# A change to a kernel

A Trainium2 kernel in Tile for eight cores. Each change is traced through the code before it is run; then its result is given, and at the end why.

## The reference

~~~python
import numpy as np
import jax
import jax.numpy as jnp
def _softmax(x, axis=-1):
    return jax.nn.softmax(x, axis=axis)
def _gelu(x):
    return jax.nn.gelu(x, approximate=True)
def _silu(x):
    return jax.nn.silu(x)
def _sigmoid(x):
    return jax.nn.sigmoid(x)
def _layernorm(x, axis=-1, eps=1e-05):
    m = jnp.mean(x, axis=axis, keepdims=True)
    v = jnp.var(x, axis=axis, keepdims=True)
    return (x - m) / jnp.sqrt(v + eps)
def _scatter_add(tgt, idx, src, axis=0):
    return tgt.at[idx].add(src)
def _segment_sum(src, seg, n):
    return jax.ops.segment_sum(src, seg, n)
kernel_name = 'mk_macaron_d1_jaxref_r8_6863ba'
def setup_float32(seed: int=0):
    np.random.seed(seed)
    _w = jnp.asarray
    def _L0_attn_setup():
        import jax, jax.numpy as jnp
        import numpy as np
        D_MODEL, H, DK, DV = (128, 16, 64, 64)
        key = jax.random.key(0)
        ks = jax.random.split(key, 9)
        s = lambda fan_in: 1.0 / np.sqrt(fan_in)
        return {'x': jax.random.normal(ks[0], (2, 256, D_MODEL), dtype=jnp.float32), 'Wq': jax.random.uniform(ks[1], (D_MODEL, H * DK), jnp.float32, -s(D_MODEL), s(D_MODEL)), 'bq': jax.random.uniform(ks[2], (H * DK,), jnp.float32, -s(D_MODEL), s(D_MODEL)), 'Wk': jax.random.uniform(ks[3], (D_MODEL, DK), jnp.float32, -s(D_MODEL), s(D_MODEL)), 'bk': jax.random.uniform(ks[4], (DK,), jnp.float32, -s(D_MODEL), s(D_MODEL)), 'Wv': jax.random.uniform(ks[5], (D_MODEL, DV), jnp.float32, -s(D_MODEL), s(D_MODEL)), 'bv': jax.random.uniform(ks[6], (DV,), jnp.float32, -s(D_MODEL), s(D_MODEL)), 'Wo': jax.random.uniform(ks[7], (H * DV, D_MODEL), jnp.float32, -s(H * DV), s(H * DV)), 'bo': jax.random.uniform(ks[8], (D_MODEL,), jnp.float32, -s(H * DV), s(H * DV))}
    _L0_attn_in = _L0_attn_setup()
    def _L0_ffn_setup():
        import jax, jax.numpy as jnp
        import numpy as np
        K = 2
        key = jax.random.key(0)
        ks = jax.random.split(key, 9)
        B, S, D, O, E = (4, 128, 128, 128, 8)
        sc = 0.02
        return {'x': jax.random.normal(ks[0], (B, S, D), dtype=jnp.float32), 'gate_w': jax.random.normal(ks[1], (D, E), dtype=jnp.float32) * sc, 'gate_b': jax.random.normal(ks[2], (E,), dtype=jnp.float32) * sc, 'w1': jax.random.normal(ks[3], (E, D, O), dtype=jnp.float32) * sc, 'b1': jax.random.normal(ks[4], (E, O), dtype=jnp.float32) * sc, 'w2': jax.random.normal(ks[5], (E, O, O), dtype=jnp.float32) * sc, 'b2': jax.random.normal(ks[6], (E, O), dtype=jnp.float32) * sc, 'w3': jax.random.normal(ks[7], (E, O, O), dtype=jnp.float32) * sc, 'b3': jax.random.normal(ks[8], (E, O), dtype=jnp.float32) * sc}
    _L0_ffn_in = _L0_ffn_setup()
    _d = {'L0_attn_x': _L0_attn_in['x'], 'L0_attn_Wq': _L0_attn_in['Wq'], 'L0_attn_bq': _L0_attn_in['bq'], 'L0_attn_Wk': _L0_attn_in['Wk'], 'L0_attn_bk': _L0_attn_in['bk'], 'L0_attn_Wv': _L0_attn_in['Wv'], 'L0_attn_bv': _L0_attn_in['bv'], 'L0_attn_Wo': _L0_attn_in['Wo'], 'L0_attn_bo': _L0_attn_in['bo'], 'L0_ffn_gate_w': _L0_ffn_in['gate_w'], 'L0_ffn_gate_b': _L0_ffn_in['gate_b'], 'L0_ffn_w1': _L0_ffn_in['w1'], 'L0_ffn_b1': _L0_ffn_in['b1'], 'L0_ffn_w2': _L0_ffn_in['w2'], 'L0_ffn_b2': _L0_ffn_in['b2'], 'L0_ffn_w3': _L0_ffn_in['w3'], 'L0_ffn_b3': _L0_ffn_in['b3']}
    _x0 = _d['L0_attn_x']
    _d['L0_attn_x'] = jax.random.normal(jax.random.fold_in(jax.random.key(0), 1), (8, 512, 128), dtype=_x0.dtype)
    del _x0
    return _d
def reference_float32(L0_attn_x, L0_attn_Wq, L0_attn_bq, L0_attn_Wk, L0_attn_bk, L0_attn_Wv, L0_attn_bv, L0_attn_Wo, L0_attn_bo, L0_ffn_gate_w, L0_ffn_gate_b, L0_ffn_w1, L0_ffn_b1, L0_ffn_w2, L0_ffn_b2, L0_ffn_w3, L0_ffn_b3):
    def _L0_attn_ref(x, Wq, bq, Wk, bk, Wv, bv, Wo, bo):
        import jax, jax.numpy as jnp
        import numpy as np
        D_MODEL, H, DK, DV = (128, 16, 64, 64)
        B, S, _ = x.shape
        q = (x @ Wq + bq).reshape(B, S, H, DK)
        k = x @ Wk + bk
        v = x @ Wv + bv
        scores = jnp.einsum('bshd,btd->bhst', q, k) / np.sqrt(DK).astype(x.dtype)
        w = jax.nn.softmax(scores, axis=-1)
        out = jnp.einsum('bhst,btd->bshd', w, v).reshape(B, S, H * DV)
        return out @ Wo + bo
    def _L0_ffn_ref(x, gate_w, gate_b, w1, b1, w2, b2, w3, b3):
        import jax, jax.numpy as jnp
        import numpy as np
        K = 2
        E = gate_w.shape[-1]
        logits = jnp.einsum('bsd,de->bse', x, gate_w) + gate_b
        probs = jax.nn.softmax(logits, axis=1)
        vals, idx = jax.lax.top_k(probs, K)
        h = jax.nn.relu(jnp.einsum('bsd,edo->ebso', x, w1) + b1[:, None, None, :])
        h = jax.nn.relu(jnp.einsum('ebso,eop->ebsp', h, w2) + b2[:, None, None, :])
        y = jax.nn.relu(jnp.einsum('ebso,eop->ebsp', h, w3) + b3[:, None, None, :])
        onehot = jax.nn.one_hot(idx, E, dtype=x.dtype)
        w_tok = jnp.einsum('bske,bsk->bse', onehot, vals)
        ind = onehot.max(axis=2)
        v = jnp.einsum('ebso,bse->eo', y, w_tok)
        out = jnp.einsum('bse,eo->bso', ind, v)
        return out
    x = L0_attn_x
    x = x + 0.5 * _L0_ffn_ref(_layernorm(x, axis=-1), L0_ffn_gate_w, L0_ffn_gate_b, L0_ffn_w1, L0_ffn_b1, L0_ffn_w2, L0_ffn_b2, L0_ffn_w3, L0_ffn_b3)
    x = x + _L0_attn_ref(_layernorm(x, axis=-1), L0_attn_Wq, L0_attn_bq, L0_attn_Wk, L0_attn_bk, L0_attn_Wv, L0_attn_bv, L0_attn_Wo, L0_attn_bo)
    x = x + 0.5 * _L0_ffn_ref(_layernorm(x, axis=-1), L0_ffn_gate_w, L0_ffn_gate_b, L0_ffn_w1, L0_ffn_b1, L0_ffn_w2, L0_ffn_b2, L0_ffn_w3, L0_ffn_b3)
    return x
_drawn_inputs = setup_float32
def setup_float32(seed=0):
    import zlib
    import numpy as np
    out = dict(_drawn_inputs(seed))
    spreads = {}
    factors = {'L0_attn_Wq': 4.941,
     'L0_attn_bq': 8.0,
     'L0_attn_Wk': 5.005,
     'L0_attn_bk': 64.0,
     'L0_attn_Wv': 2.986,
     'L0_attn_bo': 9.178,
     'L0_ffn_gate_b': 64.0,
     'L0_ffn_w1': 8.0,
     'L0_ffn_b1': 8.0,
     'L0_ffn_w2': 8.0,
     'L0_ffn_b2': 8.0,
     'L0_ffn_w3': 4.378,
     'L0_attn_bv': 4.343}
    for name, (base, spread) in spreads.items():
        noise = np.random.default_rng([zlib.crc32(name.encode()), seed]).standard_normal(out[name].shape)
        drawn = base * np.exp(spread * noise) if base else spread * noise
        out[name] = jnp.asarray(drawn.astype(out[name].dtype))
    for name, factor in factors.items():
        out[name] = (out[name] * factor).astype(out[name].dtype)
    return out
def setup_inputs():
    return {k: jnp.asarray(v).astype(jnp.bfloat16) for k, v in setup_float32(0).items()}
def reference(**inputs):
    out = reference_float32(**{k: v.astype(jnp.float32) for k, v in inputs.items()})
    return jax.tree.map(lambda v: v.astype(jnp.bfloat16), out)
~~~

## The kernel

This version passes the check below.

~~~python
from concourse import bass, mybir
ACT = mybir.ActivationFunctionType
ALU = mybir.AluOpType
AX = mybir.AxisListType
ENG = mybir.EngineType
F32 = mybir.dt.float32
BF = mybir.dt.bfloat16
F16 = mybir.dt.float16
ALL = [list(range(8))]
def input_shard_spec():
    return {"L0_attn_x": (("core_a", "core_b", "hbm"), None, None)}
def kernel(tc, ins, outs):
    nc = tc.nc
    out = outs[0]
    I = ins
    with tc.sbuf_pool(name="const", bufs=1) as cst, tc.sbuf_pool(name="work", bufs=1) as wk, tc.sbuf_pool(name="rot", bufs=2) as rot:
        ve = {n: cst.tile([128 if n == "a" else 64, 128], BF, name=f"ve{n}") for n in "ac"}
        xall = cst.tile([128, 8, 512], BF, name="xall")
        iall = cst.tile([64, 8, 512], BF, name="iall")
        nc.scalar.preload_act_table_set("natural_log_exp_and_others")
        with tc.collective(replica_groups=ALL, shared_outs=[ve["a"][:], ve["c"][:], xall[:], iall[:]], sems=4) as cc, \
                tc.manual_schedule(engines={ENG.PE, ENG.Activation, ENG.DVE, ENG.Pool}):
            body(tc, nc, I, out, cst, wk, rot, cc, ve, xall, iall)
def body(tc, nc, I, out, cst, wk, rot, cc, ve, xall, iall):
    sem = dict(zip("acxi", cc.sems))
    x = cst.tile([128, 4, 128], BF, name="x")
    nc.sync.dma_start(x[:], I["L0_attn_x"].rearrange("b (p j) d -> p (b j) d", j=4))
    rows = cst.tile([128, 128], BF, name="rows")
    nc.vector.memset(rows[:], 0.0)
    w1 = cst.tile([128, 8, 128], BF, name="w1")
    w2 = cst.tile([128, 8, 128], BF, name="w2")
    w3 = cst.tile([128, 8, 128], BF, name="w3")
    gw = cst.tile([128, 8], BF, name="gw")
    nb3 = cst.tile([128, 8, 128], BF, name="nb3")
    b3r = cst.tile([8, 128], BF, name="b3r")
    bvp = cst.tile([128, 64], BF, name="bvp")
    bop = cst.tile([128, 128], BF, name="bop")
    wk2 = cst.tile([128, 2, 64], BF, name="wk2")
    wv = cst.tile([128, 64], BF, name="wv")
    wq = cst.tile([128, 1024], BF, name="wq")
    wo = cst.tile([128, 8, 128], BF, name="wo")
    nc.sync.dma_start(rows[0:8, :], I["L0_ffn_b1"][:, :])
    nc.sync.dma_start(rows[8:16, :], I["L0_ffn_b2"][:, :])
    nc.sync.dma_start(w1[:], I["L0_ffn_w1"].rearrange("e d o -> d e o"))
    nc.sync.dma_start(rows[16:24, :], I["L0_attn_bq"].rearrange("(r c) -> r c", c=128))
    nc.sync.dma_start(rows[24:32, :], I["L0_ffn_b3"][:, :])
    nc.sync.dma_start(gw[:], I["L0_ffn_gate_w"][:, :])
    nc.sync.dma_start(w2[:], I["L0_ffn_w2"].rearrange("e d o -> d e o"))
    nc.sync.dma_start(nb3[:].rearrange("p e o -> p (e o)"), I["L0_ffn_b3"].rearrange("(a e) o -> a (e o)", a=1).to_broadcast([128, 1024]))
    nc.sync.dma_start(w3[:], I["L0_ffn_w3"].rearrange("e d o -> d e o"))
    nc.sync.dma_start(b3r[:], I["L0_ffn_b3"][:, :])
    nc.sync.dma_start(wk2[:, 0, :], I["L0_attn_Wk"][:, :])
    nc.sync.dma_start(wk2[:, 1, :], I["L0_attn_Wk"][:, :])
    nc.sync.dma_start(wv[:], I["L0_attn_Wv"][:, :])
    nc.sync.dma_start(wq[:], I["L0_attn_Wq"][:, :])
    nc.sync.dma_start(wo[:], I["L0_attn_Wo"].rearrange("(c p) o -> p c o", p=128))
    warm = cst.tile([128, 512], BF, name="warm")
    nc.vector.memset(warm[:], 0.0)
    eps = cst.tile([128, 1], F32, name="eps")
    nc.vector.memset(eps[:], 1e-5)
    mhalf = cst.tile([128, 1], F32, name="mhalf")
    nc.gpsimd.memset(mhalf[:], -0.5)
    onec = cst.tile([128, 1], BF, name="onec")
    nc.vector.memset(onec[:], 1.0)
    id32 = cst.tile([128, 128], F32, name="id32")
    nc.gpsimd.memset(id32[:], 1.0)
    nc.gpsimd.affine_select(out=id32[:], in_=id32[:], compare_op=ALU.is_equal, fill=0.0, base=0, pattern=[[-1, 128]], channel_multiplier=1)
    row0 = cst.tile([128, 128], BF, name="row0")
    nc.gpsimd.memset(row0[:], 0.0)
    nc.gpsimd.memset(row0[0:1, :], 1.0)
    nc.gpsimd.memset(bvp[:], 0.0)
    nc.gpsimd.memset(bop[:], 0.0)
    nc.sync.dma_start(bvp[0:1, :], I["L0_attn_bv"].rearrange("(a e) -> a e", a=1))
    nc.sync.dma_start(bop[0:1, :], I["L0_attn_bo"].rearrange("(a e) -> a e", a=1))
    id16 = cst.tile([128, 128], F16, name="id16")
    nc.vector.tensor_copy(id16[:], id32[:])
    idb = cst.tile([128, 128], BF, name="idb")
    nc.vector.tensor_copy(idb[:], id32[:])
    kT = wk.tile([128, 512], F16, name="kT")
    va = wk.tile([128, 4, 65], F16, name="va")
    nc.vector.memset(va[:, :, 64:65], 1.0)
    biasT = cst.tile([128, 24], F32, name="biasT")
    one32 = cst.tile([128, 128], F32, name="one32")
    nc.gpsimd.memset(one32[:], 1.0)
    idm = cst.tile([8, 2, 8], F32, name="idm")
    nc.gpsimd.memset(idm[:], 0.0)
    nc.gpsimd.tensor_copy(idm[:, 0, 0:7], id32[0:8, 0:7])
    nc.gpsimd.tensor_copy(idm[:, 1, 0:6], id32[0:8, 0:6])
    b3f = cst.tile([8, 128], F32, name="b3f")
    class LN:
        def __init__(s, nm):
            s.st = wk.tile([128, 4, 6], F32, name=f"st{nm}")
            s.mv = wk.tile([128, 4, 2], F32, name=f"mv{nm}")
            s.rs = wk.tile([128, 4], F32, name=f"rstd{nm}")
            s.nm = wk.tile([128, 4], F32, name=f"nmean{nm}")
        def bst(s, src, j):
            nc.vector.bn_stats(s.st[:, j, :], src)
        def bag(s, j):
            nc.vector.bn_aggr(s.mv[:, j, :], s.st[:, j, :])
        def stats(s, src, j):
            s.bst(src, j)
            s.bag(j)
        def rstd(s, lo, hi):
            js = slice(lo, hi)
            nc.scalar.activation(s.rs[:, js], s.mv[:, js, 1], ACT.Ln, bias=eps[:])
            nc.scalar.activation(s.rs[:, js], s.rs[:, js], ACT.Exp, scale=-0.5)
        def rstd_pool(s, lo, hi):
            nc.vector.tensor_scalar(s.rs[:, lo:hi], s.mv[:, lo:hi, 1], 1e-5, None, ALU.add)
            nc.gpsimd.tensor_tensor(s.rs[:, lo:hi], s.rs[:, lo:hi], mhalf[:].to_broadcast([128, hi - lo]), ALU.pow)
        def negm(s, lo, hi, eng=nc.vector):
            eng.tensor_scalar(s.nm[:, lo:hi], s.mv[:, lo:hi, 0], -1.0, None, ALU.mult)
        def norm(s, dst, src, j):
            nc.vector.tensor_scalar(dst, src, s.mv[:, j, 0:1], s.rs[:, j:j + 1], ALU.subtract, ALU.mult)
        def norm_pool(s, dst, src, j):
            nc.gpsimd.tensor_scalar(dst, src, s.nm[:, j:j + 1], s.rs[:, j:j + 1], ALU.add, ALU.mult)
    xn = wk.tile([128, 4, 128], F32, name="xn")
    hi = wk.tile([128, 4, 128], F16, name="hi")
    lo = wk.tile([128, 4, 128], F16, name="lo")
    hT = wk.tile([128, 512], F16, name="hT")
    lT = wk.tile([128, 512], F16, name="lT")
    h1 = wk.tile([128, 8, 512], BF, name="h1")
    h2 = wk.tile([128, 8, 512], BF, name="h2")
    y = wk.tile([128, 8, 512], BF, name="y")
    iTs = {n: wk.tile([128 if n == "a" else 64, 512], BF, name=f"iT{n}") for n in "ac"}
    def dummies(t, k, n=512):
        for _ in range(k):
            nc.tensor.matmul(t[:, 0:n], warm[:, 0:128], warm[:, 0:n], start=True, stop=True)
    def ffn(nm, pa, pb):
        iT = iTs[nm]
        R = 16 if nm == "a" else 8
        vp = pa.tile([128, 8], F32, name="vp")
        G = {}
        shifted = set(range(8))
        def layer12(e, layer, eng):
            ps = pb.tile([128, 512], F32, name="psa" if eng == "a" else "psd", bufs=3 if eng == "a" else 2)
            w, s_, dst = (w1, None, h1) if layer == 0 else (w2, h1, h2)
            nc.tensor.matmul(ps[:], w[:, e, :], hT[:] if layer == 0 else s_[:, e, :], start=True, stop=True)
            b = biasT[:, layer * 8 + e:layer * 8 + e + 1]
            if eng == "a":
                nc.scalar.activation(dst[:, e, :], ps[:], ACT.Relu, bias=b)
            else:
                nc.vector.tensor_scalar(dst[:, e, :], ps[:], b, 0.0, ALU.add, ALU.max)
        def layer3(e, eng="v"):
            if eng == "a":
                ps = pb.tile([128, 4, 128], F32, name="psa", bufs=3)
                nc.tensor.matmul(ps[:], idb[:, 24 + e:25 + e].to_broadcast([128, 128]), rows[:].unsqueeze(1).to_broadcast([128, 4, 128]), start=True, stop=True)
                for j in range(4):
                    nc.tensor.matmul(ps[:, j, :], h2[:, e, j * 128:(j + 1) * 128], w3[:, e, :], start=False, stop=True, skip_group_check=True)
                nc.scalar.activation(y[:, e, :].rearrange("p (j o) -> p j o", j=4), ps[:], ACT.Relu)
                shifted.discard(e)
                return
            ps = pb.tile([128, 4, 128], F32, name="psd", bufs=2)
            for j in range(4):
                nc.tensor.matmul(ps[:, j, :], h2[:, e, j * 128:(j + 1) * 128], w3[:, e, :], start=True, stop=True)
            nc.vector.scalar_tensor_tensor(y[:, e, :].rearrange("p (j o) -> p j o", j=4), nb3[:, e, :].unsqueeze(1).to_broadcast([128, 4, 128]), -1.0, ps[:], ALU.mult, ALU.max)
        def vmm(e):
            for j in range(4):
                nc.tensor.matmul(vp[:, e:e + 1], y[:, e, j * 128:(j + 1) * 128], G["wh"][:, j, e:e + 1], start=(e == 0 and j == 0), stop=True, skip_group_check=True)
        def gate1():
            nc.gpsimd.tensor_tensor(lo[:], xn[:], hi[:], ALU.subtract)
        def gate2(cp=nc.vector.tensor_copy):
            tp2 = pa.tile([128, 512], F16, name="tp")
            for j in range(4):
                nc.tensor.transpose(tp2[:, j * 128:(j + 1) * 128], lo[:, j, :], id16[:])
            cp(lT[:], tp2[:])
        def logits():
            pt = pa.tile([128, 4, 8], F32, name="lg")
            for j in range(4):
                nc.tensor.matmul(pt[:, j, :], hT[:, j * 128:(j + 1) * 128], gw[:], start=j == 0, stop=True, skip_group_check=True)
            for j in range(4):
                nc.tensor.matmul(pt[:, j, :], lT[:, j * 128:(j + 1) * 128], gw[:], start=False, stop=True, skip_group_check=True)
            mx = wk.tile([128, 8], F32, name="mx")
            nc.vector.tensor_reduce(mx[:], pt[:].rearrange("p j e -> p e j"), axis=AX.X, op=ALU.max)
            G["pt"], G["mx"] = pt, mx
        def gmax():
            mt = pa.tile([8, 128], F32, name="tp")
            nc.tensor.transpose(mt[:], G["mx"][:], id32[:])
            nmx = wk.tile([8, 1], F32, name="nmx")
            nc.vector.tensor_reduce(nmx[:], mt[:], axis=AX.X, op=ALU.max, negate=True)
            dg = wk.tile([8, 8], F32, name="dg")
            nc.vector.tensor_scalar(dg[:], id32[0:8, 0:8], nmx[:], None, ALU.mult)
            G["dg"] = dg
        def gexp():
            pt = G["pt"]
            nc.tensor.matmul(pt[:], one32[0:8, :], G["dg"][:].unsqueeze(1).to_broadcast([8, 4, 8]), start=False, stop=True, skip_group_check=True)
            pu = wk.tile([128, 4, 8], F32, name="pu")
            nc.scalar.activation(pu[:], pt[:], ACT.Exp)
            G["pu"] = pu
        def gsum0():
            pj = wk.tile([128, 8], F32, name="pj")
            nc.vector.tensor_reduce(pj[:], G["pu"][:].rearrange("p j e -> p e j"), axis=AX.X, op=ALU.add)
            G["pj"] = pj
        def gsum():
            sp = pa.tile([128, 8], F32, name="tp")
            nc.tensor.matmul(sp[:], one32[:], G["pj"][:], start=True, stop=True)
            rs = wk.tile([128, 8], F32, name="rsum")
            nc.vector.reciprocal(rs[:], sp[:])
            pe = wk.tile([128, 4, 8], F32, name="pe")
            nc.vector.tensor_tensor(pe[:], G["pu"][:], rs[:].unsqueeze(1).to_broadcast([128, 4, 8]), ALU.mult)
            G["pe"] = pe
        def gate4b():
            pe = G["pe"]
            t8 = wk.tile([128, 4, 8], F32, name="t8")
            for j in range(4):
                nc.vector.max(t8[:, j, :], pe[:, j, :])
            ind = wk.tile([128, 4, 8], BF, name="ind")
            nc.vector.tensor_tensor(ind[:], pe[:], t8[:, :, 1:2].to_broadcast([128, 4, 8]), ALU.is_ge)
            wh = wk.tile([128, 4, 8], BF, name="wh")
            nc.vector.scalar_tensor_tensor(wh[:], pe[:], 0.5, ind[:], ALU.mult, ALU.mult)
            indr = wk.tile([128, 4, R, 8], BF, name="indr")
            for j in range(4):
                nc.gpsimd.tensor_copy(indr[:, j], ind[:, j, :].unsqueeze(1).to_broadcast([128, R, 8]))
            G["indr"], G["wh"] = indr, wh
        def gate5():
            ip = pa.tile([8 * R, 512], BF, name="tp")
            for j in range(4):
                nc.tensor.transpose(ip[:, j * 128:(j + 1) * 128], G["indr"][:, j].rearrange("p a b -> p (a b)"), idb[:])
            nc.vector.tensor_copy(iT[:], ip[:])
            if nm == "c":
                cc.remote_dma_broadcast_einops(iall[:], iT[:], remote_sem=sem["i"], repeat="R p f -> S p R f")
        def wsum0():
            wsp = pa.tile([8, 1], F32, name="tp")
            for j in range(4):
                nc.tensor.matmul(wsp[:], G["wh"][:, j, :], onec[:], start=j == 0, stop=j == 3)
            dw = wk.tile([8, 8], F32, name="dw")
            nc.vector.tensor_scalar(dw[:], idm[:, nm == "c"], wsp[:], None, ALU.mult)
            G["dw"] = dw
        def wsum():
            nc.tensor.matmul(vp[:], b3f[:], G["dw"][:], start=False, stop=True, skip_group_check=True)
        A, B, C = (lambda e, g="a": layer12(e, 0, g)), (lambda e, g="a": layer12(e, 1, g)), layer3
        if nm == "a":
            gate1()
            A(0), A(1, "v"), A(2), B(0)
            gate2()
            A(3, "v"), B(1), A(4)
            nc.gpsimd.tensor_copy(b3f[:], b3r[:])
            logits()
            B(2), C(0)
            gmax()
            A(5), C(1), B(3)
            gexp()
            A(6)
            gsum0()
            C(2), B(4)
            gsum()
            gate4b()
            A(7), C(3), B(5), C(4), B(6), B(7)
            wsum0()
            C(5), C(7, "a"), C(6)
            vmm(0), vmm(1), vmm(2), vmm(3), vmm(4)
            wsum()
            pd = pa.tile([128, 512], F32, name="lg")
            dummies(pd, 2)
            vmm(5), vmm(7), vmm(6)
            assert shifted == set(range(7))
        else:
            B(0)
            logits()
            B(1)
            gmax()
            B(2), C(0)
            gexp()
            B(3)
            gsum0()
            C(1)
            gsum()
            B(4), C(2)
            gate4b()
            B(5), C(3), B(6), B(7), C(4)
            wsum0()
            C(6, "a"), C(5), C(7, "a")
            gate5()
            vmm(0), vmm(1), vmm(2), vmm(3), vmm(4), vmm(6)
            wsum()
            vmm(5), vmm(7)
            pd = None
            assert shifted == set(range(6))
        vs = wk.tile([128, 8], F32, name="vs")
        nc.vector.tensor_copy(vs[:], vp[:])
        if pd is not None:
            dummies(pd, 2)
        vt = pa.tile([8, 128], F32, name="tp")
        nc.tensor.transpose(vt[:], vs[:], id32[:])
        vh = wk.tile([8, 128], BF, name=f"vh{nm}")
        vl = wk.tile([8, 128], BF, name="vl") if nm == "a" else None
        pat = "R p f -> S (R p) f"
        nc.vector.tensor_copy(vh[:], vt[:])
        i1 = cc.remote_dma_broadcast_einops(ve[nm][0:64, :], vh[:], remote_sem=sem[nm], repeat=pat)
        if nm == "a":
            nc.vector.tensor_tensor(vl[:], vt[:], vh[:], ALU.subtract)
            i1 += cc.remote_dma_broadcast_einops(ve[nm][64:128, :], vl[:], remote_sem=sem[nm], repeat=pat)
            gate5()
        return i1
    with tc.psum_pool(name="pa1", bufs=1, reuse_waits="tile") as pa, tc.psum_pool(name="pb1", bufs=4, reuse_waits="tile") as pb:
        wps = pa.tile([128, 512], F32, name="vp")
        dummies(wps, 9)
        bt = pa.tile([128, 24], BF, name="lg")
        L = LN("a")
        L.bst(x[:, 0, :], 0)
        L.bst(x[:, 1, :], 1)
        L.bag(0)
        L.bst(x[:, 2, :], 2)
        L.bag(1)
        L.rstd(0, 2)
        L.bst(x[:, 3, :], 3)
        L.bag(2)
        L.negm(0, 2, nc.gpsimd)
        L.bag(3)
        L.rstd(2, 4)
        L.negm(2, 4, nc.gpsimd)
        tps = [pb.tile([128, 256], F16, name="psa", bufs=3) for _ in range(2)]
        for j in range(4):
            L.norm(hi[:, j, :], x[:, j, :], j)
            L.norm_pool(xn[:, j, :], x[:, j, :], j)
            nc.tensor.transpose(tps[j // 2][:, (j % 2) * 128:(j % 2) * 128 + 128], hi[:, j, :], id16[:])
            if j == 1:
                nc.scalar.copy(hT[:, 0:256], tps[0][:])
        nc.tensor.transpose(bt[:], rows[0:24, :], idb[0:24, 0:24])
        nc.vector.tensor_copy(hT[:, 256:512], tps[1][:])
        nc.vector.tensor_copy(biasT[:], bt[:])
        dummies(wps, 2)
        inc_a = ffn("a", pa, pb)
        dummies(pa.tile([128, 512], F32, name="lg"), 4)
    LC = LN("c")
    x1 = wk.tile([128, 4, 128], F32, name="x1")
    x2 = wk.tile([128, 4, 128], F32, name="x2")
    with tc.psum_pool(name="pav", bufs=1, reuse_waits="tile") as pav, tc.psum_pool(name="psc", bufs=3, reuse_waits="tile") as psc, \
            tc.psum_pool(name="pm", bufs=1, reuse_waits="tile") as pm:
        acc = pav.tile([128, 4, 128], F32, name="av")
        accf = acc[:].rearrange("p a b -> p (a b)")
        nc.tensor.matmul(accf, idb[:], x[:].rearrange("p a b -> p (a b)"), start=True, stop=True)
        cc.wait_inc(sem["a"], inc_a, acquire=[ve["a"][:]])
        for j in range(4):
            nc.tensor.matmul(acc[:, j, :], iTs["a"][:, j * 128:(j + 1) * 128], ve["a"][:], start=False, stop=True, skip_group_check=True)
        L = LN("b")
        xa = wk.tile([128, 4, 128], F16, name="xa")
        xaT = wk.tile([128, 512], F16, name="xaT")
        steps = [(j, g) for j in range(4) for g in range(2)]
        n = len(steps)
        rcall = wk.tile([128, 16, 4], F32, name="rcall")
        qTs, wts, avs, ons, oTs = {}, {}, {}, {}, {}
        def qproj(i):
            j, g = steps[i]
            qp = pm.tile([128, 4, 128], F32, name="m")
            for u in range(4):
                pr = g * 4 + u
                nc.tensor.matmul(qp[:, u, :], wq[:, pr * 128:(pr + 1) * 128], xaT[:, j * 128:(j + 1) * 128], start=True, stop=True)
            qT = rot.tile([128, 4, 128], F16, name="qT")
            nc.vector.tensor_tensor(qT[:], qp[:], biasT[:, 16 + g * 4:20 + g * 4].unsqueeze(2).to_broadcast([128, 4, 128]), ALU.add)
            qTs[i] = [qT]
        def qproj0(qb):
            qps = (pm.tile([128, 2, 128], F32, name="m")[:], qb)
            for h in range(2):
                nc.tensor.matmul(qps[h], rows[:], idb[:, 16 + 2 * h:18 + 2 * h].unsqueeze(2).to_broadcast([128, 2, 128]), start=True, stop=True)
            yield
            for u in range(4):
                nc.tensor.matmul(qps[u // 2][:, u % 2, :], wq[:, u * 128:(u + 1) * 128], xaT[:, 0:128], start=False, stop=True, skip_group_check=True)
            qTs[0] = [wk.tile([128, 2, 128], F16, name=f"qT0{h}") for h in range(2)]
            nc.vector.tensor_copy(qTs[0][0][:], qps[0])
            nc.scalar.copy(qTs[0][1][:], qps[1])
            yield
        def scores(i, c, sc=None):
            if c == 0:
                wts[i] = rot.tile([128, 4, 2, 4, 128], BF, name="wt_att")
            if sc is None:
                sc = psc.tile([128, 2, 512], F32, name="sc")
            for ab in range(2):
                pr_ = slice(ab * 64, ab * 64 + 64)
                w = 512 // len(qTs[i])
                for h, qT in enumerate(qTs[i]):
                    nc.tensor.matmul(sc[:, ab, h * w:(h + 1) * w], kT[pr_, c * 128:(c + 1) * 128], qT[pr_].rearrange("p a b -> p (a b)"), start=True, stop=True)
            nc.scalar.activation(wts[i][:, c].rearrange("p a h s -> p (a h s)"), sc[:].rearrange("p a s -> p (a s)"), ACT.Exp, scale=0.125)
        def av_mm(i, ab):
            avs[i, ab] = av = pav.tile([128, 4, 65], F32, name="av")
            for u in range(4):
                for c in range(4):
                    nc.tensor.matmul(av[:, u, :], wts[i][:, c, ab, u, :], va[:, c, :], start=c == 0, stop=c == 3)
        def av_part(i, ab, cs):
            av = avs[i, ab]
            for c in cs:
                for u in range(4):
                    nc.tensor.matmul(av[:, u, :], wts[i][:, c, ab, u, :], va[:, c, :], start=c == 0 and u == 0, stop=True, skip_group_check=True)
        def norm(i, ab):
            if ab == 0:
                ons[i] = rot.tile([128, 4, 2, 64], F16, name="on")
            av = avs[i, ab]
            rc = rcall[:, i * 2 + ab, :]
            nc.vector.reciprocal(rc, av[:, :, 64])
            nc.vector.tensor_tensor(ons[i][:, :, ab, :], av[:, :, 0:64], rc.unsqueeze(2).to_broadcast([128, 4, 64]), ALU.mult)
        def otr(i, ot):
            for u in range(4):
                nc.tensor.transpose(ot[:, u, :], ons[i][:, u].rearrange("p a d -> p (a d)"), id16[:])
            oT = rot.tile([128, 4, 128], F16, name="oT")
            nc.vector.tensor_copy(oT[:], ot[:])
            oTs[i] = oT
        def womm(i, wp, first=True):
            g = steps[i][1]
            for u in range(4):
                nc.tensor.matmul(wp[:], oTs[i][:, u, :], wo[:, g * 4 + u, :], start=first and u == 0, stop=True, skip_group_check=True)
        def addx(i, wp, r):
            j = steps[i][0]
            nc.vector.tensor_tensor(x2[:, j, :], wp[:], r[:, j, :], ALU.add)
        mt16 = lambda: pm.tile([128, 4, 128], F16, name="m")
        mt32 = lambda: pm.tile([128, 128], F32, name="m")
        wk2f = wk2[:].rearrange("p a b -> p (a b)")
        kps = psc.tile([128, 2, 512], F32, name="sc")[:, 0]
        dma_ = psc.tile([128, 2, 512], F32, name="sc")
        dm = psc.tile([128, 2, 512], F32, name="sc")
        def tile_in(j, eng):
            tpa = dma_[:, j, 0:64].bitcast(F16)
            nc.tensor.transpose(tpa, xa[:, j, :], id16[:])
            eng(xaT[:, j * 128:(j + 1) * 128], tpa)
        def kproj(j0, j1, eng):
            kp = kps[:, j0 * 128:j1 * 128]
            nc.tensor.matmul(kp, wk2f, xaT[:, j0 * 128:j1 * 128], start=True, stop=True)
            eng(kT[:, j0 * 128:j1 * 128], kp)
        def vproj():
            vps = pm.tile([128, 4, 64], F32, name="m")
            nc.tensor.matmul(vps[:], row0[:], bvp[:].unsqueeze(1).to_broadcast([128, 4, 64]), start=True, stop=True)
            for c in range(4):
                nc.tensor.matmul(vps[:, c, :], xaT[:, c * 128:(c + 1) * 128], wv[:], start=False, stop=True, skip_group_check=True)
            nc.vector.tensor_copy(va[:, :, 0:64], vps[:])
        q0 = qproj0(dm[:, 1, 0:256].rearrange("p (a b) -> p a b", a=2))
        next(q0)
        dummies(dm[:, 0, :], 4)
        ca, cv = nc.scalar.copy, nc.vector.tensor_copy
        L.stats(acc[:, 0, :], 0)
        L.rstd(0, 1)
        L.bst(acc[:, 1, :], 1)
        L.bst(acc[:, 2, :], 2)
        L.bag(1)
        L.bst(acc[:, 3, :], 3)
        L.bag(2)
        L.norm(xa[:, 0, :], acc[:, 0, :], 0)
        L.bag(3)
        L.rstd(1, 4)
        tile_in(0, cv)
        L.norm(xa[:, 1, :], acc[:, 1, :], 1)
        dummies(dm[:, 0, :], 1)
        kproj(0, 1, ca)
        next(q0)
        L.norm(xa[:, 2, :], acc[:, 2, :], 2)
        tile_in(1, ca)
        L.norm(xa[:, 3, :], acc[:, 3, :], 3)
        kproj(1, 2, ca)
        scores(0, 0, dma_)
        tpb = pm.tile([128, 256], F16, name="m")
        for j in (2, 3):
            nc.tensor.transpose(tpb[:, j * 128 - 256:j * 128 - 128], xa[:, j, :], id16[:])
        cv(xaT[:, 256:512], tpb[:])
        scores(0, 1, dm)
        kproj(2, 4, cv)
        qproj(1)
        scores(0, 2)
        scores(0, 3)
        nc.tensor.matmul(accf, row0[:], bop[:].unsqueeze(1).to_broadcast([128, 4, 128]), start=False, stop=True, skip_group_check=True)
        nc.vector.tensor_copy(x1[:], acc[:])
        vproj()
        def wo_add(i):
            wp = mt32()
            womm(i, wp)
            j, g = steps[i]
            addx(i, wp, x2 if g else x1)
            if g:
                LC.stats(x2[:, j, :], j)
        for i in range(1, n):
            scores(i, 0)
            scores(i, 1)
            if i >= 3:
                wo_add(i - 3)
            if i + 2 == n:
                LC.negm(0, 2)
                LC.rstd_pool(0, 2)
            av_mm(i - 1, 0)
            norm(i - 1, 0)
            if i + 1 < n:
                qproj(i + 1)
            else:
                otr(i - 2, mt16())
            if i + 2 == n:
                for j in range(2):
                    LC.norm(hi[:, j, :], x2[:, j, :], j)
                    LC.norm_pool(xn[:, j, :], x2[:, j, :], j)
            scores(i, 2)
            if i + 1 == n:
                wo_add(i - 2)
                LC.negm(2, 3)
                LC.rstd_pool(2, 3)
            scores(i, 3)
            av_mm(i - 1, 1)
            norm(i - 1, 1)
            if i >= 2 and i + 1 < n:
                otr(i - 2, mt16())
        i = n - 1
        t1 = psc.tile([128, 2, 512], F32, name="sc")
        for ab in range(2):
            avs[i, ab] = t1[:, ab, 0:260].rearrange("p (u d) -> p u d", u=4)
        for ab in range(2):
            av_part(i, ab, (0, 1, 2))
        t2 = psc.tile([128, 2, 512], F32, name="sc")
        tp = t2[:, 0, 0:256].bitcast(F16)
        fps_ = t2[0:1, 1, 0:64]
        wp3 = t1[:, 1, 300:428]
        for j in range(2):
            nc.tensor.transpose(tp[:, j * 128:(j + 1) * 128], hi[:, j, :], id16[:])
        for ab in range(2):
            av_part(i, ab, (3,))
        LC.norm(hi[:, 2, :], x2[:, 2, :], 2)
        LC.norm_pool(xn[:, 2, :], x2[:, 2, :], 2)
        nc.gpsimd.tensor_tensor(lo[:, 0:3], xn[:, 0:3], hi[:, 0:3], ALU.subtract)
        ot = mt16()
        for u in range(4):
            nc.tensor.transpose(ot[:, u, :], ons[i - 1][:, u].rearrange("p a d -> p (a d)"), id16[:])
        oTs[i - 1] = rot.tile([128, 4, 128], F16, name="oT")
        nc.scalar.copy(oTs[i - 1][:], ot[:])
        nc.tensor.transpose(tp[:, 256:384], hi[:, 2, :], id16[:])
        nc.scalar.copy(hT[:, 0:384], tp[:, 0:384])
        lb = [pav.tile([128, 384], F32, name="av"), psc.tile([128, 384], F32, name="sc")]
        def early(e, ps, eng="a", dmy=0):
            ps = ps[:]
            for _ in range(dmy):
                nc.tensor.matmul(ps, warm[:, 0:128], warm[:, 0:384], start=True, stop=True)
            nc.tensor.matmul(ps, w1[:, e, :], hT[:, 0:384], start=True, stop=True)
            if eng == "a":
                nc.scalar.activation(h1[:, e, 0:384], ps, ACT.Relu, bias=biasT[:, e:e + 1])
            else:
                nc.vector.tensor_scalar(h1[:, e, 0:384], ps, biasT[:, e:e + 1], 0.0, ALU.add, ALU.max)
        ons[i] = rot.tile([128, 4, 2, 64], F16, name="on")
        rc = rcall[:, i * 2:i * 2 + 2, :]
        av2 = t1[:, :, 0:260].rearrange("p a (u d) -> p a u d", u=4)
        nc.vector.reciprocal(rc, av2[:, :, :, 64])
        nc.vector.tensor_tensor(ons[i][:].rearrange("p u a d -> p a u d"), av2[:, :, :, 0:64], rc.unsqueeze(3).to_broadcast([128, 2, 4, 64]), ALU.mult)
        okt = wk.tile([128, 64], F32, name="okt")
        okb = wk.tile([128, 64], BF, name="okb")
        okd = wk.tile([1, 64], F32, name="okd")
        flag = wk.tile([1, 1], F32, name="flag")
        rcf = rcall[:].rearrange("p a b -> p (a b)")
        nc.vector.tensor_scalar(okt[:], rcf, 1e30, None, ALU.is_le)
        nc.vector.scalar_tensor_tensor(okb[:], rcf, 1e-26, okt[:], ALU.is_ge, ALU.mult)
        dummies(lb[0], 1, 384)
        otr(i, mt16())
        womm(i - 1, wp3)
        early(0, lb[0])
        early(1, lb[1])
        nc.tensor.matmul(fps_, onec[:], okb[:], start=True, stop=True)
        nc.scalar.activation(okd[:], fps_, ACT.Copy, accum_out=flag[:])
        womm(i, wp3, False)
        early(2, lb[0])
        addx(i, wp3, x1)
        LC.stats(x2[:, 3, :], 3)
        LC.negm(3, 4)
        LC.rstd_pool(3, 4)
        early(3, lb[1], dmy=1)
        all_ok = 0x46000000
        fv = nc.values_load(flag[0:1, 0:1].bitcast(mybir.dt.int32), min_val=0, max_val=all_ok)
        with tc.If(fv != all_ok):
            qf = wk.tile([128, 128], F16, name="qf")
            bqs = wk.tile([128, 1], F32, name="bqs")
            nm = wk.tile([128, 1], F32, name="nm")
            wf = wk.tile([128, 512], BF, name="wf")
            wT = wk.tile([128, 4, 128], BF, name="wT")
            rf = wk.tile([128, 1], F32, name="rf")
            sg = t1[:, 0, :]
            wtp = t1[:, 1, 0:256].bitcast(BF)
            xt = wk.tile([128, 128], F16, name="xt")
            xr = wk.tile([128, 1, 128], F32, name="xr")
            wqs = wk.tile([128, 128], BF, name="wqs")
            wos = wk.tile([128, 128], BF, name="wos")
            onf = wk.tile([128, 2, 64], F16, name="onf")
            oTf = wk.tile([128, 128], F16, name="oTf")
            with tc.For_i(0, 4, 1) as jr:
                nc.vector.tensor_copy(xt[:], xaT[:, bass.ds(jr * 128, 128)])
                nc.vector.tensor_copy(xr[:], x1[:, bass.ds(jr, 1), :])
                with tc.For_i(0, 8, 1) as pr:
                    nc.vector.tensor_copy(wqs[:], wq[:, bass.ds(pr * 128, 128)])
                    nc.vector.tensor_copy(wos[:].rearrange("p (a b) -> p a b", a=1), wo[:, bass.ds(pr, 1), :])
                    nc.vector.tensor_copy(bqs[:], biasT[:, bass.ds(pr + 16, 1)])
                    qp = pm.tile([128, 128], F32, name="m")
                    nc.tensor.matmul(qp[:], wqs[:], xt[:], start=True, stop=True)
                    nc.vector.tensor_scalar(qf[:], qp[:], bqs[:], None, ALU.add)
                    for ab in range(2):
                        pr_ = slice(ab * 64, ab * 64 + 64)
                        nc.tensor.matmul(sg, qf[pr_, :], kT[pr_, :], start=True, stop=True)
                        nc.vector.tensor_reduce(nm[:], sg, axis=AX.X, op=ALU.max, negate=True)
                        nc.vector.tensor_scalar(nm[:], nm[:], 0.125, None, ALU.mult)
                        nc.scalar.activation(wf[:], sg, ACT.Exp, bias=nm[:], scale=0.125)
                        for c in range(4):
                            nc.tensor.transpose(wtp[:, c * 128:(c + 1) * 128], wf[:, c * 128:(c + 1) * 128], idb[:])
                        nc.vector.tensor_copy(wT[:].rearrange("p a b -> p (a b)"), wtp)
                        avf = t2[:, 0, 0:65]
                        for c in range(4):
                            nc.tensor.matmul(avf, wT[:, c, :], va[:, c, :], start=c == 0, stop=c == 3)
                        nc.vector.reciprocal(rf[:], avf[:, 64:65])
                        nc.vector.tensor_scalar(onf[:, ab, :], avf[:, 0:64], rf[:], None, ALU.mult)
                    ot = pm.tile([128, 128], F16, name="m")
                    nc.tensor.transpose(ot[:], onf[:].rearrange("p a d -> p (a d)"), id16[:])
                    nc.vector.tensor_copy(oTf[:], ot[:])
                    wp = mt32()
                    nc.tensor.matmul(wp[:], oTf[:], wos[:], start=True, stop=True)
                    nc.vector.tensor_tensor(xr[:, 0, :], wp[:], xr[:, 0, :], ALU.add)
                nc.vector.tensor_copy(x2[:, bass.ds(jr, 1), :], xr[:])
            for j in range(4):
                LC.stats(x2[:, j, :], j)
            LC.negm(0, 4)
            LC.rstd_pool(0, 4)
            for j in range(3):
                LC.norm(hi[:, j, :], x2[:, j, :], j)
                LC.norm_pool(xn[:, j, :], x2[:, j, :], j)
            nc.gpsimd.tensor_tensor(lo[:, 0:3], xn[:, 0:3], hi[:, 0:3], ALU.subtract)
            for j in range(3):
                nc.tensor.transpose(wtp[:, j * 128:(j + 1) * 128].bitcast(F16), hi[:, j, :], id16[:])
            nc.vector.tensor_copy(hT[:, 0:384], wtp[:, 0:384].bitcast(F16))
            for e in range(4):
                early(e, lb[e % 2])
        LC.norm(hi[:, 3, :], x2[:, 3, :], 3)
        LC.norm_pool(xn[:, 3, :], x2[:, 3, :], 3)
        nc.gpsimd.tensor_tensor(lo[:, 3], xn[:, 3], hi[:, 3], ALU.subtract)
        t1 = psc.tile([128, 4, 128], F32, name="sc")
        t2 = psc.tile([128, 2, 512], F32, name="sc")
        l3 = (t2[:, 0, :].rearrange("p (a b) -> p a b", a=4), t1[:])
        tp3 = t2[:, 1, 0:64].bitcast(F16)
        early(4, pm.tile([128, 384], F32, name="m"))
        nc.tensor.transpose(tp3, hi[:, 3, :], id16[:])
        nc.vector.tensor_copy(hT[:, 384:512], tp3)
        for h in range(2):
            nc.tensor.matmul(l3[h], rows[:], idb[:, 4 * h:4 * h + 4].unsqueeze(2).to_broadcast([128, 4, 128]), start=True, stop=True)
        early(5, lb[0])
        early(6, lb[1], "v")
        for e in range(8):
            nc.tensor.matmul(l3[e // 4][:, e % 4, :], w1[:, e, :], hT[:, 384:512], start=False, stop=True, skip_group_check=True)
        nc.scalar.activation(h1[:, 0:4, 384:512], l3[0], ACT.Relu)
        nc.scalar.activation(h1[:, 4:8, 384:512], l3[1], ACT.Relu)
        lot = pav.tile([128, 512], F16, name="av")
        for j in range(4):
            nc.tensor.transpose(lot[:, j * 128:(j + 1) * 128], lo[:, j, :], id16[:])
        nc.vector.tensor_copy(lT[:], lot[:])
        early(7, pm.tile([128, 384], F32, name="m"), "v")
    with tc.psum_pool(name="pa2", bufs=1, reuse_waits="tile") as pa, tc.psum_pool(name="pb2", bufs=4, reuse_waits="tile") as pb:
        xs = wk.tile([128, 512], BF, name="xs")
        nc.gpsimd.tensor_copy(xs[:], x2[:].rearrange("p a b -> p (a b)"))
        cc.remote_dma_broadcast_einops(xall[:], xs[:], remote_sem=sem["x"], repeat="R p f -> S p R f")
        inc_c = ffn("c", pa, pb)
    ob = wk.tile([128, 8, 512], BF, name="ob")
    ov = out.rearrange("b (p j) d -> p b (j d)", j=4)
    with tc.psum_pool(name="pf", bufs=1, reuse_waits="tile") as pf:
        cc.wait_inc(sem["x"], 16, acquire=[xall[:]])
        cc.wait_inc(sem["i"], 16, acquire=[iall[:]])
        cc.wait_inc(sem["c"], inc_c, acquire=[ve["c"][:]])
        fps = [pf.tile([128, 4, 128], F32, name=f"fp{b}") for b in range(8)]
        for b in range(8):
            nc.tensor.matmul(fps[b][:].rearrange("p a b -> p (a b)"), idb[:], xall[:, b, :], start=True, stop=True)
        for b in range(8):
            fp = fps[b]
            for j in range(4):
                nc.tensor.matmul(fp[:, j, :], iall[:, b, j * 128:(j + 1) * 128], ve["c"][:], start=False, stop=True, skip_group_check=True)
            src = fp[:].rearrange("p a b -> p (a b)")
            if b % 2 == 0:
                nc.scalar.copy(ob[:, b, :], src)
            else:
                nc.vector.tensor_copy(ob[:, b, :], src)
            nc.sync.dma_start(ov[:, b, :], ob[:, b, :])
~~~

## The check

Each version is built for the chip and then run in the instruction-level simulator with its race detector on. The run must end, and the outputs must be finite and agree with the reference within bounds. A version can fail by a data race, a semaphore race, a deadlock, NaN or inf, wrong values, a read of memory that it has not written, or a refusal by the build. The simulator fills memory that was never written with NaN and refuses most reads of bytes that still belong to an earlier tile. Tile gives a tile its slot at its first write; tiles of one tag take their slots in the order in which the code first writes them, while other ready work may be reordered; a deadlock over slots is found when the kernel is built. The race detector takes semaphore waits and drains, with what follows from them, as order. Queue order serves between TensorE's matmuls and transposes, except in the row-tile case below; on another engine it does not order a compute instruction's write after an earlier compute instruction's read, whatever the distance. It also counts as data races, when nothing orders them, two engines on one PSUM bank and 32-partition quadrant, reads included; two matmuls from different row tiles of one tiling mode into one bank and quadrant; and two Pool instructions in which different Q7 cores both read or both write the same 16 partitions, the cores being counted from each operand's start partition. A wait on an engine's compute instruction covers its earlier compute instructions. Most reads of SBUF or PSUM bytes last written under another tensor's name are refused, padding included.

## Change 1, to the kernel above

~~~diff
--- before.py
+++ after.py
@@ -482,75 +482,94 @@
                     LC.norm(hi[:, j, :], x2[:, j, :], j)
                     LC.norm_pool(xn[:, j, :], x2[:, j, :], j)
             scores(i, 2)
-            if i + 1 == n:
-                wo_add(i - 2)
-                LC.negm(2, 3)
-                LC.rstd_pool(2, 3)
             scores(i, 3)
             av_mm(i - 1, 1)
             norm(i - 1, 1)
-            if i >= 2 and i + 1 < n:
+            if i + 1 == n:
+                wo_add(i - 2)
+                LC.negm(2, 3, nc.gpsimd)
+                LC.rstd_pool(2, 3)
+            elif i >= 2:
                 otr(i - 2, mt16())
         i = n - 1
         t1 = psc.tile([128, 2, 512], F32, name="sc")
         for ab in range(2):
             avs[i, ab] = t1[:, ab, 0:260].rearrange("p (u d) -> p u d", u=4)
-        for ab in range(2):
-            av_part(i, ab, (0, 1, 2))
-        t2 = psc.tile([128, 2, 512], F32, name="sc")
-        tp = t2[:, 0, 0:256].bitcast(F16)
-        fps_ = t2[0:1, 1, 0:64]
-        wp3 = t1[:, 1, 300:428]
+            av_part(i, ab, (0, 1))
+        tp = pm.tile([128, 256], F16, name="m")
         for j in range(2):
             nc.tensor.transpose(tp[:, j * 128:(j + 1) * 128], hi[:, j, :], id16[:])
+        nc.vector.tensor_copy(hT[:, 0:256], tp[:])
         for ab in range(2):
-            av_part(i, ab, (3,))
-        LC.norm(hi[:, 2, :], x2[:, 2, :], 2)
-        LC.norm_pool(xn[:, 2, :], x2[:, 2, :], 2)
-        nc.gpsimd.tensor_tensor(lo[:, 0:3], xn[:, 0:3], hi[:, 0:3], ALU.subtract)
+            av_part(i, ab, (2,))
         ot = mt16()
         for u in range(4):
             nc.tensor.transpose(ot[:, u, :], ons[i - 1][:, u].rearrange("p a d -> p (a d)"), id16[:])
         oTs[i - 1] = rot.tile([128, 4, 128], F16, name="oT")
         nc.scalar.copy(oTs[i - 1][:], ot[:])
-        nc.tensor.transpose(tp[:, 256:384], hi[:, 2, :], id16[:])
-        nc.scalar.copy(hT[:, 0:384], tp[:, 0:384])
-        lb = [pav.tile([128, 384], F32, name="av"), psc.tile([128, 384], F32, name="sc")]
-        def early(e, ps, eng="a", dmy=0):
-            ps = ps[:]
-            for _ in range(dmy):
-                nc.tensor.matmul(ps, warm[:, 0:128], warm[:, 0:384], start=True, stop=True)
-            nc.tensor.matmul(ps, w1[:, e, :], hT[:, 0:384], start=True, stop=True)
-            if eng == "a":
-                nc.scalar.activation(h1[:, e, 0:384], ps, ACT.Relu, bias=biasT[:, e:e + 1])
-            else:
-                nc.vector.tensor_scalar(h1[:, e, 0:384], ps, biasT[:, e:e + 1], 0.0, ALU.add, ALU.max)
-        ons[i] = rot.tile([128, 4, 2, 64], F16, name="on")
+        def bias1(dst, e0, ne, t):
+            nc.tensor.matmul(dst, rows[:], idb[:, e0:e0 + ne].unsqueeze(2).to_broadcast([128, ne, t]), start=True, stop=True)
+        t2 = psc.tile([128, 2, 512], F32, name="sc")
+        t2v = t2[:].rearrange("p a (e t) -> p (a e) t", t=256)
+        for e in range(4):
+            nc.tensor.matmul(t2v[:, e, :], w1[:, e, :], hT[:, 0:256], start=True, stop=True)
+        for ab in range(2):
+            av_part(i, ab, (3,))
+        for e in range(4):
+            nc.scalar.activation(h1[:, e, 0:256], t2v[:, e, :], ACT.Relu, bias=biasT[:, e:e + 1])
         rc = rcall[:, i * 2:i * 2 + 2, :]
         av2 = t1[:, :, 0:260].rearrange("p a (u d) -> p a u d", u=4)
         nc.vector.reciprocal(rc, av2[:, :, :, 64])
-        nc.vector.tensor_tensor(ons[i][:].rearrange("p u a d -> p a u d"), av2[:, :, :, 0:64], rc.unsqueeze(3).to_broadcast([128, 2, 4, 64]), ALU.mult)
+        onh = [wk.tile([128, 2, 2, 64], F16, name=f"onh{h}") for h in range(2)]
+        for h in range(2):
+            us = slice(2 * h, 2 * h + 2)
+            nc.vector.tensor_tensor(onh[h][:].rearrange("p u a d -> p a u d"), av2[:, :, us, 0:64], rc[:, :, us].unsqueeze(3).to_broadcast([128, 2, 2, 64]), ALU.mult)
         okt = wk.tile([128, 64], F32, name="okt")
         okb = wk.tile([128, 64], BF, name="okb")
         okd = wk.tile([1, 64], F32, name="okd")
         flag = wk.tile([1, 1], F32, name="flag")
         rcf = rcall[:].rearrange("p a b -> p (a b)")
         nc.vector.tensor_scalar(okt[:], rcf, 1e30, None, ALU.is_le)
-        nc.vector.scalar_tensor_tensor(okb[:], rcf, 1e-26, okt[:], ALU.is_ge, ALU.mult)
-        dummies(lb[0], 1, 384)
-        otr(i, mt16())
+        LC.norm_pool(xn[:, 2, :], x2[:, 2, :], 2)
+        nc.gpsimd.tensor_tensor(lo[:, 0:3], xn[:, 0:3], hi[:, 0:3], ALU.subtract)
+        wp3 = pav.tile([128, 128], F32, name="av")
         womm(i - 1, wp3)
-        early(0, lb[0])
-        early(1, lb[1])
+        t3 = psc.tile([128, 2, 512], F32, name="sc")
+        t3v = t3[:].rearrange("p a (e t) -> p (a e) t", t=256)
+        for h in range(2):
+            bias1(t3v[:, 2 * h:2 * h + 2, :], 4 + 2 * h, 2, 256)
+        for e in range(4):
+            nc.tensor.matmul(t3v[:, e, :], w1[:, 4 + e, :], hT[:, 0:256], start=False, stop=True, skip_group_check=True)
+        oth = (pm.tile([128, 2, 128], F16, name="m")[:], t1[:, 0, 0:128].bitcast(F16).rearrange("p (a b) -> p a b", a=2))
+        oTh = [wk.tile([128, 2, 128], F16, name=f"oTh{h}") for h in range(2)]
+        for h in range(2):
+            for u in range(2):
+                nc.tensor.transpose(oth[h][:, u, :], onh[h][:, u].rearrange("p a d -> p (a d)"), id16[:])
+            nc.vector.tensor_copy(oTh[h][:], oth[h])
+            if h == 0:
+                nc.vector.scalar_tensor_tensor(okb[:], rcf, 1e-26, okt[:], ALU.is_ge, ALU.mult)
+        nc.scalar.activation(h1[:, 4:8, 0:256], t3v, ACT.Relu)
+        g = steps[i][1]
+        for u in range(4):
+            nc.tensor.matmul(wp3[:], oTh[u // 2][:, u % 2, :], wo[:, g * 4 + u, :], start=False, stop=True, skip_group_check=True)
+        fps_ = t1[0:1, 1, 0:64]
         nc.tensor.matmul(fps_, onec[:], okb[:], start=True, stop=True)
         nc.scalar.activation(okd[:], fps_, ACT.Copy, accum_out=flag[:])
-        womm(i, wp3, False)
-        early(2, lb[0])
+        LC.norm(hi[:, 2, :], x2[:, 2, :], 2)
         addx(i, wp3, x1)
         LC.stats(x2[:, 3, :], 3)
-        LC.negm(3, 4)
-        LC.rstd_pool(3, 4)
-        early(3, lb[1], dmy=1)
+        LC.negm(3, 4, nc.gpsimd)
+        tp2 = pm.tile([128, 128], F16, name="m")
+        nc.tensor.transpose(tp2[:], hi[:, 2, :], id16[:])
+        nc.scalar.copy(hT[:, 256:384], tp2[:])
+        t4 = psc.tile([128, 2, 512], F32, name="sc")
+        t4v = t4[:].rearrange("p a (e t) -> p (a e) t", t=128)
+        for h in range(2):
+            bias1(t4v[:, 4 * h:4 * h + 4, :], 4 * h, 4, 128)
+        for e in range(8):
+            nc.tensor.matmul(t4v[:, e, :], w1[:, e, :], hT[:, 256:384], start=False, stop=True, skip_group_check=True)
+        LC.rstd(3, 4)
+        nc.scalar.activation(h1[:, :, 256:384], t4v, ACT.Relu)
         all_ok = 0x46000000
         fv = nc.values_load(flag[0:1, 0:1].bitcast(mybir.dt.int32), min_val=0, max_val=all_ok)
         with tc.If(fv != all_ok):
@@ -560,8 +579,8 @@
             wf = wk.tile([128, 512], BF, name="wf")
             wT = wk.tile([128, 4, 128], BF, name="wT")
             rf = wk.tile([128, 1], F32, name="rf")
-            sg = t1[:, 0, :]
-            wtp = t1[:, 1, 0:256].bitcast(BF)
+            sg = t3[:, 0, :]
+            wtp = t3[:, 1, 0:256].bitcast(BF)
             xt = wk.tile([128, 128], F16, name="xt")
             xr = wk.tile([128, 1, 128], F32, name="xr")
             wqs = wk.tile([128, 128], BF, name="wqs")
@@ -587,7 +606,7 @@
                         for c in range(4):
                             nc.tensor.transpose(wtp[:, c * 128:(c + 1) * 128], wf[:, c * 128:(c + 1) * 128], idb[:])
                         nc.vector.tensor_copy(wT[:].rearrange("p a b -> p (a b)"), wtp)
-                        avf = t2[:, 0, 0:65]
+                        avf = t4[:, 0, 0:65]
                         for c in range(4):
                             nc.tensor.matmul(avf, wT[:, c, :], va[:, c, :], start=c == 0, stop=c == 3)
                         nc.vector.reciprocal(rf[:], avf[:, 64:65])
@@ -601,8 +620,8 @@
                 nc.vector.tensor_copy(x2[:, bass.ds(jr, 1), :], xr[:])
             for j in range(4):
                 LC.stats(x2[:, j, :], j)
-            LC.negm(0, 4)
-            LC.rstd_pool(0, 4)
+            LC.negm(0, 4, nc.gpsimd)
+            LC.rstd(0, 4)
             for j in range(3):
                 LC.norm(hi[:, j, :], x2[:, j, :], j)
                 LC.norm_pool(xn[:, j, :], x2[:, j, :], j)
@@ -610,31 +629,27 @@
             for j in range(3):
                 nc.tensor.transpose(wtp[:, j * 128:(j + 1) * 128].bitcast(F16), hi[:, j, :], id16[:])
             nc.vector.tensor_copy(hT[:, 0:384], wtp[:, 0:384].bitcast(F16))
-            for e in range(4):
-                early(e, lb[e % 2])
+            for e in range(8):
+                nc.tensor.matmul(sg[:, 0:384], w1[:, e, :], hT[:, 0:384], start=True, stop=True)
+                nc.scalar.activation(h1[:, e, 0:384], sg[:, 0:384], ACT.Relu, bias=biasT[:, e:e + 1])
         LC.norm(hi[:, 3, :], x2[:, 3, :], 3)
         LC.norm_pool(xn[:, 3, :], x2[:, 3, :], 3)
         nc.gpsimd.tensor_tensor(lo[:, 3], xn[:, 3], hi[:, 3], ALU.subtract)
-        t1 = psc.tile([128, 4, 128], F32, name="sc")
-        t2 = psc.tile([128, 2, 512], F32, name="sc")
-        l3 = (t2[:, 0, :].rearrange("p (a b) -> p a b", a=4), t1[:])
-        tp3 = t2[:, 1, 0:64].bitcast(F16)
-        early(4, pm.tile([128, 384], F32, name="m"))
-        nc.tensor.transpose(tp3, hi[:, 3, :], id16[:])
-        nc.vector.tensor_copy(hT[:, 384:512], tp3)
+        tp3 = pm.tile([128, 128], F16, name="m")
+        l3 = (pav.tile([128, 4, 128], F32, name="av"), psc.tile([128, 4, 128], F32, name="sc"))
         for h in range(2):
-            nc.tensor.matmul(l3[h], rows[:], idb[:, 4 * h:4 * h + 4].unsqueeze(2).to_broadcast([128, 4, 128]), start=True, stop=True)
-        early(5, lb[0])
-        early(6, lb[1], "v")
+            bias1(l3[h][:], 4 * h, 4, 128)
+        nc.tensor.transpose(tp3[:], hi[:, 3, :], id16[:])
+        nc.vector.tensor_copy(hT[:, 384:512], tp3[:])
+        lot = psc.tile([128, 512], F16, name="sc")
+        for j in range(3):
+            nc.tensor.transpose(lot[:, j * 128:(j + 1) * 128], lo[:, j, :], id16[:])
         for e in range(8):
             nc.tensor.matmul(l3[e // 4][:, e % 4, :], w1[:, e, :], hT[:, 384:512], start=False, stop=True, skip_group_check=True)
-        nc.scalar.activation(h1[:, 0:4, 384:512], l3[0], ACT.Relu)
-        nc.scalar.activation(h1[:, 4:8, 384:512], l3[1], ACT.Relu)
-        lot = pav.tile([128, 512], F16, name="av")
-        for j in range(4):
-            nc.tensor.transpose(lot[:, j * 128:(j + 1) * 128], lo[:, j, :], id16[:])
+        nc.scalar.activation(h1[:, 0:4, 384:512], l3[0][:], ACT.Relu)
+        nc.tensor.transpose(lot[:, 384:512], lo[:, 3, :], id16[:])
         nc.vector.tensor_copy(lT[:], lot[:])
-        early(7, pm.tile([128, 384], F32, name="m"), "v")
+        nc.vector.tensor_scalar(h1[:, 4:8, 384:512], l3[1][:], 0.0, None, ALU.max)
     with tc.psum_pool(name="pa2", bufs=1, reuse_waits="tile") as pa, tc.psum_pool(name="pb2", bufs=4, reuse_waits="tile") as pb:
         xs = wk.tile([128, 512], BF, name="xs")
         nc.gpsimd.tensor_copy(xs[:], x2[:].rearrange("p a b -> p (a b)"))
~~~

### Trace

1. The hunks, in order.
 - Loop, i=7: `wo_add(i - 2)`, `negm`, `rstd_pool` move after `norm(i - 1, 1)`. `negm` goes to Pool. Touches pm "m", x2, LC.mv/nm/rs column 2.
 - Tail start: t1 (psc "sc") keeps av_part. `tp` is now a pm tile. hT is filled as 0:256 first. t2 holds layer 1 for experts 0..3 on 256 tokens.
 - `bias1` is new. onh, oTh (wk) replace ons[7], oTs[7]. wp3 moves to pav "av". t3 holds experts 4..7, and oth uses pm plus t1 bank 0.
 - hi/lo/xn column 2: `norm_pool` and the `lo[:, 0:3]` subtraction come early, `LC.norm(hi[:, 2...` comes late.
 - fps_ moves to t1 bank 1. tp2 (pm) and t4 (psc) serve tokens 256:384. `LC.rstd(3, 4)` goes to ACT.
 - If block: sg, wtp in t3, avf in t4, 8 experts inline.
 - End: l3 = (pav, psc), tp3 pm, lot psc, DVE max for experts 4..7.

2. Moved wo_add. At i=7, `otr(i - 2, mt16())` runs in the qproj else-branch, so oTs[5] exists when `wo_add(5)` runs. steps[5]=(2,1), so `addx` writes x2[:,2] as wp + x2, and `LC.stats` writes mv column 2. `wo_add(4)` at i=7 wrote x2[:,2] first. The `elif i >= 2` covers i=2..6 as before. Closed.

3. "sc" slots, bufs=3, 4 KiB (two banks) each. Order: s(7,1), s(7,2), s(7,3), t1, t2, t3, t4, l3[1], lot. t1, t2, t3 reuse the three score slots, released by ACT Exp instructions issued earlier. t4 reuses t2, whose last readers are the four Relu activations into `h1[:, e, 0:256]`, placed before the t4 bias1 matmuls. l3[1] takes t1's slot, whose last reader is `nc.scalar.activation(okd[:], fps_, ...)`, and lot takes t3's or t4's, both last used in the If. With "av" 1 bank and "m" 1 bank, 6+1+1=8 banks. Does any instruction wait on a later one? PE's wait for okd needs okb and fps_, both issued earlier. No cycle.

4. "m", bufs=1: wo_add's wp, tp, ot, oth[0], tp2, the If's tiles, tp3. Each reader is written before the next tile's first write: hT copy, oTs[6] copy, oTh[0] copy, hT[256:384] copy. "av": av(6,1) is read by `norm(6,1)`; then wp3, read by addx; then l3[0]. Closed.

5. bias1. lhsT rows[128,128], rhs idb columns e0.. broadcast: the output is rows[e, o], which is b1. The sizes are 2x256 and 4x128, 512 each, one bank. t3v elements 2h, 2h+1 fill bank h, and t4v elements 4h..4h+3 fill bank h. Each start=True clears its own bank only, then start=False adds. The Trainium skill's PSUM page says a first_mm clears bits over the whole bank; does a second bias1 clear the first? They are in different banks, so no.

6. t2v has two start=True matmuls per bank. The second clears bits of the first, not its data, and nothing accumulates afterwards. ACT reading t2v[:,0] while PE writes t2v[:,1] would be a same-bank conflict, but both are one tensor, and Tile serializes same-bank pairs within a tensor. Closed.

7. t1 reuse. av parts sit at columns 0:260 of both banks. DVE reads them for rc, onh[0], onh[1]. oth[1] writes t1[:,0,0:128] as 256 F16: it needs onh[1], so those reads are done. fps_ writes t1[0:1,1,0:64], ordered after the same DVE reads. Both are t1's own name and are written before being read. Sum of flag: 64 x 128 = 8192 = 0x46000000, unchanged. rcall columns 14,15 come from the reciprocal before okt and okb. Closed.

8. Final product. `onh[h]` takes u in 2h..2h+1. `oTh[u // 2][:, u % 2, :]` meets `wo[:, g * 4 + u, :]` with g=1. wp3 already holds womm(6) with its first start=True; these add. `addx(i, wp3, x1)` gives x2[:,3]: x1 plus both groups. Correct.

9. h1 coverage: tokens 0:256 by t2 (0..3) and t3 (4..7); 256:384 by t4; 384:512 by l3. All 8 x 512 are written. hT: 0:256, 256:384, 384:512 are each written before their matmuls. Operands are legal: DVE and ACT read PSUM, and Pool only touches SBUF.

10. The column-2 hi/lo sequence. The text order is `LC.norm_pool(xn[:, 2, :], x2[:, 2, :], 2)`, then `nc.gpsimd.tensor_tensor(lo[:, 0:3], xn[:, 0:3], hi[:, 0:3], ALU.subtract)`, and only much later, after the okd activation, `LC.norm(hi[:, 2, :], x2[:, 2, :], 2)`. Who wrote hi[:,2] before the subtraction? At i=6 only `for j in range(2)` writes hi columns 0 and 1. The last earlier writer of column 2 is `L.norm(hi[:, j, :], x[:, j, :], j)` of the first FFN. So the subtraction reads LN(x) there, not LN(x2). Before the change, `LC.norm(hi[:, 2...` stood ahead of it.

11. Could Tile order it the other way? Dependencies follow the traced order: the Pool read precedes the DVE write, so the DVE write waits on Pool (a write after read). That rules out a race and fixes the stale value on every schedule. The bytes were written under the name hi, so no unwritten read occurs, and the value is finite.

12. Is lo[:,2] recomputed? The If recomputes it, but only when the flag differs from all_ok. Later lines write `lo[:, 3]` only. `gate1()` runs only in the "a" branch. So `lot` transposes the wrong lo[:,2] into lT[:,256:384].

13. Effect. In ffn("c"), `logits()` adds hT·gw and lT·gw. For columns 256:384 the sum is (xn_c + hi_c - hi_a)·gw, an error of (LN(x2) - LN(x))·gw. The first FFN and the attention both add to x, with weights scaled by 8, 4 and more, so LN(x2)-LN(x) is far from rounding size. Logits have a spread near 0.02·sqrt(128)=0.23, so the error is comparable with the gaps between experts. For one token in four on every core (j=2), the softmax over tokens and the top-2 choice `is_ge` change, and a flipped expert swaps a whole row of v, itself a sum over all 4096 tokens. The w sums and thus v change also.

14. End block. lot's first three transposes, then l3 matmuls, then `lo[:, 3]`: the Pool write precedes its transpose. l3[0] is read by ACT and l3[1] by DVE, in different banks. tp3 is read by DVE after its transpose. Closed.

15. Weighing. Steps 2 to 9 and 14 find no cycle, unwritten read, bank conflict or illegal operand. Steps 10 to 13 give a certain stale operand on every schedule: finite and ordered, reaching the second gate for a quarter of the tokens. The only reservation is how wide the bounds are against changed expert choices. The forecast is wrong values.

Verdict before the run: it gives wrong values (chance of passing: 6 in 100).

### Result

The version gave wrong values.

~~~text
AssertionError: relative error 1.584483e-01 > 2e-2
assert 0.1584482619120864 < 0.02
~~~

## Trying a fix

Step 10 found the fault behind relative error 1.584483e-01 against 2e-2: `lo[:, 0:3]` subtracts the first FFN's `hi[:, 2]`. The subtraction has to follow `LC.norm(hi[:, 2...`; moving it there keeps that norm late. The If and column 3 already normalise first.

~~~diff
--- before.py
+++ after.py
@@ -532,5 +532,4 @@
         nc.vector.tensor_scalar(okt[:], rcf, 1e30, None, ALU.is_le)
         LC.norm_pool(xn[:, 2, :], x2[:, 2, :], 2)
-        nc.gpsimd.tensor_tensor(lo[:, 0:3], xn[:, 0:3], hi[:, 0:3], ALU.subtract)
         wp3 = pav.tile([128, 128], F32, name="av")
         womm(i - 1, wp3)
@@ -557,4 +556,5 @@
         nc.scalar.activation(okd[:], fps_, ACT.Copy, accum_out=flag[:])
         LC.norm(hi[:, 2, :], x2[:, 2, :], 2)
+        nc.gpsimd.tensor_tensor(lo[:, 0:3], xn[:, 0:3], hi[:, 0:3], ALU.subtract)
         addx(i, wp3, x1)
         LC.stats(x2[:, 3, :], 3)
~~~

All three columns of `hi` and `xn` then come from x2 when Pool subtracts, so the second gate gets the right residual. Pool waits for a DVE norm that depends only on earlier work, and `lot` reads `lo` later, so no cycle appears. No tile or byte is added. The failing run reached the comparison, which argues against races or deadlock; a second numerical slip hidden by the large error is the remaining risk. Chance of passing: 92 in 100.

The patched version passed the check.

The pass confirms that the stale operand was the whole fault behind the message; the patched version was not run on a chip. The patch cures it. It gives up the early subtraction of columns 0 and 1, whose operands were ready and which now waits with column 2 for the late norm. Moving `LC.norm(hi[:, 2, :], x2[:, 2, :], 2)` back above the subtraction would mend it too, at the cost of the late norm.

## Why change 1 failed

Tile takes dependencies from the order of the code: a read traced before a write gets the value written earlier, and the write waits for it. Order is thus assured, and the right value is not. A chip would compute the same wrong operand. In the kernel before the change the norm stood before the subtraction, with only the `norm_pool` line between them.

The trace in hindsight. Step 10 decided it, and step 11 rightly excluded a race and an unwritten read. Step 3, on the slots of `t1` to `t4`, rightly finds no cycle, and "a sum over all 4096 tokens" in step 13 holds: the reference's `'ebso,bse->eo'` sums over batch and position, 8 x 512, and the matmuls with `ve` add the partial v of all eight cores. Step 13 is too narrow in one place: only a quarter of the logits are wrong, but the softmax normaliser of each expert runs over the 512 tokens of a batch, so the probabilities of the other tokens change too. Its size argument was an estimate; the run settled the doubt in step 15 about the bounds, and the pass of the patched version bears out that steps 2 to 9 and 14 hid no second fault that the check finds.

To carry over. When a change reorders the writes and reads of a reused tile, check every read that overlaps a moved write: a read that now stands before the write it needs gets whatever the bytes held earlier, properly ordered, with no race reported.
